# A change to a kernel

A Trainium2 kernel in raw Bass for eight cores. Each change is traced through the code before it is run; then its result is given, and at the end why.

## The inputs

From the reference program:

~~~python
kernel_name = 'mk_prb_d1_jaxref_1024_345941'
def setup_inputs(seed: int = 0):
    np.random.seed(seed)
    _w = jnp.asarray
    def _L0_attn_setup():
        import jax, jax.numpy as jnp
        import numpy as np
        from jax import lax
        D_MODEL = 1024
        N_HEADS = 8
        D_HEAD = 64
        D_INNER = N_HEADS * D_HEAD
        B, T = (4, 4096)
        LN_EPS = 1e-05
        NORM_EPS = 1e-12
        key = jax.random.key(seed)
        ks = jax.random.split(key, 6)
        s_proj = (2.0 / (D_MODEL + D_INNER)) ** 0.5
        x = jax.random.normal(ks[0], (B, T, D_MODEL), jnp.float32)
        Wq = jax.random.normal(ks[1], (D_MODEL, D_INNER), jnp.float32) * s_proj
        Wk = jax.random.normal(ks[2], (D_MODEL, D_INNER), jnp.float32) * s_proj
        Wv = jax.random.normal(ks[3], (D_MODEL, D_INNER), jnp.float32) * s_proj
        Wa = jax.random.normal(ks[4], (D_MODEL, D_INNER), jnp.float32) * s_proj
        ba = jnp.full((D_INNER,), 3.0, jnp.float32)
        Wo = jax.random.normal(ks[5], (D_INNER, D_MODEL), jnp.float32) * s_proj
        gamma = jnp.ones((D_MODEL,), jnp.float32)
        beta = jnp.zeros((D_MODEL,), jnp.float32)
        return {'x': x, 'Wq': Wq, 'Wk': Wk, 'Wv': Wv, 'Wa': Wa, 'ba': ba, 'Wo': Wo, 'gamma': gamma, 'beta': beta}
    _L0_attn_in = _L0_attn_setup()
    def _L0_ffn_setup():
        import jax, jax.numpy as jnp
        import numpy as np
        D_IN, D_HID = (1024, 4096)
        def _ternary(key, shape):
            return jax.random.randint(key, shape, -1, 2).astype(jnp.float32)
        def _tlin(x, w, s):
            return jnp.einsum('bsi,oi->bso', x, w) * s
        key = jax.random.key(seed)
        ks = jax.random.split(key, 12)
        inv = lambda fan: 1.0 / np.sqrt(fan).astype(np.float32)
        return {'x': jax.random.normal(ks[0], (4, 2048, D_IN), dtype=jnp.float32), 'w1_w': _ternary(ks[1], (D_HID, D_IN)), 'w1_s': jax.random.uniform(ks[2], (D_HID,), dtype=jnp.float32) * inv(D_IN), 'w2_w': _ternary(ks[3], (D_HID, D_IN)), 'w2_s': jax.random.uniform(ks[4], (D_HID,), dtype=jnp.float32) * inv(D_IN), 'h1_w': _ternary(ks[5], (D_HID, D_HID)), 'h1_s': jax.random.uniform(ks[6], (D_HID,), dtype=jnp.float32) * inv(D_HID), 'h2_w': _ternary(ks[7], (D_HID, D_HID)), 'h2_s': jax.random.uniform(ks[8], (D_HID,), dtype=jnp.float32) * inv(D_HID), 'w3_w': _ternary(ks[9], (D_IN, D_HID)), 'w3_s': jax.random.uniform(ks[10], (D_IN,), dtype=jnp.float32) * inv(D_HID)}
    _L0_ffn_in = _L0_ffn_setup()
    _d = {
        "L0_attn_x": _L0_attn_in["x"],
        "L0_attn_Wq": _L0_attn_in["Wq"],
        "L0_attn_Wk": _L0_attn_in["Wk"],
        "L0_attn_Wv": _L0_attn_in["Wv"],
        "L0_attn_Wa": _L0_attn_in["Wa"],
        "L0_attn_ba": _L0_attn_in["ba"],
        "L0_attn_Wo": _L0_attn_in["Wo"],
        "L0_attn_gamma": _L0_attn_in["gamma"],
        "L0_attn_beta": _L0_attn_in["beta"],
        "L0_ffn_w1_w": _L0_ffn_in["w1_w"],
        "L0_ffn_w1_s": _L0_ffn_in["w1_s"],
        "L0_ffn_w2_w": _L0_ffn_in["w2_w"],
        "L0_ffn_w2_s": _L0_ffn_in["w2_s"],
        "L0_ffn_h1_w": _L0_ffn_in["h1_w"],
        "L0_ffn_h1_s": _L0_ffn_in["h1_s"],
        "L0_ffn_h2_w": _L0_ffn_in["h2_w"],
        "L0_ffn_h2_s": _L0_ffn_in["h2_s"],
        "L0_ffn_w3_w": _L0_ffn_in["w3_w"],
        "L0_ffn_w3_s": _L0_ffn_in["w3_s"],
    }
    _x0 = _d["L0_attn_x"]
    _d["L0_attn_x"] = jax.random.normal(jax.random.fold_in(jax.random.key(seed), 1), (8, 2048, 1024), dtype=_x0.dtype)
    del _x0
    return _d
~~~

## The kernel

This version passes the check below. Parts that the changes do not touch are left out, as marked.

~~~python
import numpy as np
from contextlib import ExitStack
import concourse.bass as bass
import concourse.mybir as mybir
from concourse.bass_utils import run_bass_kernel_spmd
F32 = mybir.dt.float32
BF16 = mybir.dt.bfloat16
AF = mybir.ActivationFunctionType
ALU = mybir.AluOpType
NCORES = 8
D = 1024
DI = 512
DH = 4096
T = 2048
TH = T // 2
NT128 = TH // 128
NTT = TH // 512
NDC = D // 128
NIC = DI // 128
NHC = DH // 128
CHUNK = 128
NCH = TH // CHUNK
LN_EPS = 1e-5
CLAMP = 87.0
N_U = NHC * NTT
N_W = NDC * NTT
NKC = NHC // 2
LAYER_PAIRS = (NHC // 2, NHC // 2, NDC // 2)
LAYER_OFF = (0, NHC // 2, NHC)
N_P = NHC + NDC // 2
N_STEP = 7
AFTER_P1, AFTER_P2, AFTER_P6, AFTER_P5, AFTER_P7, AFTER_P3, AFTER_P4 = range(1, 8)
NSLOT = 8
RA11, RS1, RA21, RA12, RA22 = range(5)
RING_FREE = (AFTER_P6, AFTER_P5, AFTER_P7, AFTER_P3, AFTER_P4)
def ring_index(g, j):
    return 5 * g + 3 * (g // N_P + 1) + j
def slot(g, j):
    return ring_index(g, j) % NSLOT
def u_slot(h, j):
    return ((5 * N_P + 3) * h + j) % NSLOT
SLOT_LOADS = {}
# ... lines 43 to 46 left out
        SLOT_LOADS[_g, _j] = _n[slot(_g, _j)]
AT_INDEX = {ring_index(_g, _j): (_g, _j) for _g in range(2 * N_P) for _j in range(5)}
LAYER_IN = (dict(B11=0, B12=1, B21=2, B22=3, T1=4, T2=5, T3=1, T4=6),
            dict(B11=7, B12=8, B21=9, B22=10, T1=0, T2=2, T3=8, T4=5),
            dict(B11=4, B12=1, B21=3, B22=6, T1=7, T2=9, T3=1, T4=2))
LAYER_OUT = ((7, 8, 9, 10), (4, 1, 3, 6))
PIECES = ((0, 4), (4, 8), (8, 12), (12, 15), (15, 16))
NPC = len(PIECES)
U_ORDER = [i // 2 + NKC * (i % 2) for i in range(NHC)]
A_AT = (2, 4, 22, 24)
K_AT = (6, 8, 26, 28)
Q_AT = (10, 12, 30, 32)
V_AT = 14
SQ_AFTER, TK_AFTER, QK_AFTER = 3, 8, 3
SC_AT = 38
WO_AT = 47
T_AT = (44, 48, 52, 60)
S_AT = 58
SLOTS = N_U
G_INDEX = {}
for _k in range(SLOTS):
    for _p in range(NIC):
        for _name, _at in (("a", A_AT), ("k", K_AT), ("q", Q_AT)):
            if _k in (_at[_p], _at[_p] + 1):
                G_INDEX[_name, _p, _k - _at[_p]] = len(G_INDEX)
# ... lines 72 to 79 left out
N_G = len(G_INDEX)
PROJ = [("a", 0), ("a", 1), ("k", 0), ("k", 1), ("q", 0), ("q", 1),
        ("a", 2), ("a", 3), ("k", 2), ("k", 3), ("q", 2), ("q", 3)]
LN_STATS, LN_SCALE, LN_TURN, LN_BACK, LN_EVERY = 3, 4, 5, 6, 3
CONSTS = (("ban", NIC), ("gam", NDC), ("bet", NDC), ("s1c", NHC), ("s2c", NHC), ("hs1c", NHC),
          ("hs2c", NHC), ("s3c", NDC))
N_CONST = sum(_w for _, _w in CONSTS)
def build_program():
    nc = bass.Bass("TRN2", target_bir_lowering=False, dynamic_dma_scratch_size=8192)
    def din(name, shape):
        return nc.dram_tensor(name, shape, F32, kind="ExternalInput").ap()
# ... lines 91 to 103 left out
    out_d = nc.dram_tensor("out", [D, T], F32, kind="ExternalOutput").ap()
    res_d = nc.dram_tensor("res", [D, T], F32, kind="Internal").ap()
    with ExitStack() as ctx:
        def sem(name):
            return ctx.enter_context(nc.semaphore(name))
        def sems(name, n):
            return [sem(f"{name}{i}") for i in range(n)]
        def ps(name, shape, dt, c):
            return c.enter_context(nc.psum_tensor(name, shape, dt))
# ... lines 113 to 117 left out
        x_ld = sems("x_ld", 8)
# ... lines 119 to 124 left out
        ve_xe = sem("ve_xe")
# ... lines 126 to 130 left out
        pe_gate = sem("pe_gate")
        pe_u = sem("pe_u")
        ac_u = sem("ac_u")
        ve_u = sem("ve_u")
# ... lines 135 to 170 left out
        ve_out = sem("ve_out")
        out_st = sems("out_st", 8)
        top = nc.sbuf_base + (-nc.sbuf_base) % 32
        def sb(name, shape, dt):
            nonlocal top
            size = 4 if dt == F32 else 2
            for n in shape[1:]:
                size *= n
            t = nc.alloc_sbuf_tensor_at(name, shape, dt, offset=top)
            top += size + (-size) % 32
            return t
# ... lines 182 to 191 left out
        ban, gam, bet, s1c, s2c, hs1c, hs2c, s3c = (col[name] for name, _ in CONSTS)
# ... lines 193 to 199 left out
        save = [sb(f"save{i}", [128, 512], F32) for i in range(2)]
# ... lines 201 to 214 left out
        xn = sb("xn", [128, NDC * TH], BF16)
# ... lines 216 to 238 left out
        wv_at = top
        wv = sb("wv", [128, NIC * NDC * 128], BF16)
        top = wv_at
        wo = sb("wo", [128, NIC * D], BF16)
        top = region_at[10]
        xf_t = [sb(f"xf_t{i}", [128, 512], F32) for i in range(8)]
        top = region_at[0]
        res_t = [sb(f"res_t{i}", [128, 512], F32) for i in range(8)]
        with ExitStack() as c:
            pT_xn = [ps(f"pT_xn{i}", [128, 1024], BF16, c) for i in range(3)]
            pT_x2 = [ps(f"pT_x2{i}", [128, 1024], BF16, c) for i in range(3)]
        with ExitStack() as c:
            pu, pG, pH = [], [], []
            for i in range(2):
                pu.append(ps(f"pu{2 * i}", [128, 512], F32, c))
                pG.append(ps(f"pG{i}", [128, 512], F32, c))
                pu.append(ps(f"pu{2 * i + 1}", [128, 512], F32, c))
                pH.append(ps(f"pH{i}", [128, 512], F32, c))
        with ExitStack() as c:
            pTk = [None, None]
# ... lines 259 to 274 left out
        def cols(t, c, ti):
            return t[:, c * TH + ti * 512: c * TH + (ti + 1) * 512]
        def operand(st, name, c0, c1):
            return region[LAYER_IN[st][name]][:, c0 * 512:c1 * 512]
        def u_out(oc, ti):
            name = ("B11", "B12", "B21", "B22")[2 * (oc // NKC) + ti]
            return operand(0, name, oc % NKC, oc % NKC + 1)
        def tile_cols(t, tt):
            return t[:, :].rearrange("q (c t) -> q c t", t=TH)[:, :, tt * 128:(tt + 1) * 128]
        def wait_xn_evicted(e, g):
            if g >= NT128:
                e.wait_ge(ac_xe, g - NT128 // 2 + 1)
            elif g % 2 == 0:
                e.wait_ge(ve_xe, g // 2 + 1)
            else:
                e.wait_ge(ac_xe, g // 2 + 1)
        def wait_xn2_evicted(e, g):
            if g >= NT128:
                e.wait_ge(ac_x2, g - NT128 // 2 + 1)
            elif g % 2 == 0:
                e.wait_ge(ac_x2, g // 2 + 1)
            else:
                e.wait_ge(ve_x2, g // 2 + 1)
        def x_tile(g):
            return x_tm[g][:, :] if g < NT128 else x_tm[NT128 + g % 2][:, :]
        def ln_bank(g):
            return g % 3 if g < NT128 else 3
        def ln_tile_at(h, st, n, step):
            tt, r = divmod(n - step, LN_EVERY)
            return tt if h == 0 and st == 2 and r == 0 and 0 <= tt < NT128 else None
        def proj_loads(h, j):
            return 16 * (len(PROJ) // 2 * h + j // 2 + 1)
        def u_loads(h, i):
            return 16 * (len(range(i % 3, NHC, 3)) * h + i // 3 + 1)
        def sync_program(sp):
            def load_x(h, tt):
                g = NT128 * h + tt
                sp.dma_start(out=x_tile(g), in_=x_d[g * 128:(g + 1) * 128, :]).then_inc(x_ld[tt], 16)
            for tt in range(NT128):
                load_x(0, tt)
                if tt == 1:
                    sp.dma_start(out=cv[:, :], in_=cv_d[:, :]).then_inc(vec_ld, 16)
            for h in range(2):
                t0h = h * TH
                def rows(dram, dc, ti):
                    return dram[dc * 128:(dc + 1) * 128, t0h + ti * 512:t0h + (ti + 1) * 512]
                def load_xf(j):
                    if j == 0:
                        sp.wait_ge(ac_ci, NIC * (h + 1))
                    elif j == 4:
                        sp.wait_ge(pe_o, NCH * (h + 1))
                    elif j >= 8:
                        sp.wait_ge(res_st[j % 8], 16 * (2 * h + j // 8))
                    sp.dma_start(out=xf_t[j % 8][:, :], in_=rows(xf_d, j // NTT, j % NTT)
                                 ).then_inc(xf_ld[j % 8], 16)
                for j in range(8):
                    load_xf(j)
                for j in range(N_W):
                    sp.wait_ge(ve_wo, N_W * h + j + 1)
                    sp.dma_start(out=rows(res_d, j // NTT, j % NTT), in_=xf_t[j % 8][:, :]
                                 ).then_inc(res_st[j % 8], 16)
# ... lines 336 to 339 left out
                def load_res(c):
                    for q in range(4):
                        i = 4 * c + q
                        if i >= 8:
                            sp.wait_ge(out_st[i % 8], 16 * (2 * h + i // 8))
                        sp.dma_start(out=res_t[i % 8][:, :],
                                     in_=rows(res_d, c + LAYER_PAIRS[2] * (q // 2), q % 2)
                                     ).then_inc(rt_ld[i % 8], 16)
                def next_x(tt):
                    if h == 0:
                        if tt >= 2:
                            sp.wait_ge(ve_sc, NT128 + tt - 1)
                        load_x(1, tt)
# ... lines 353 to 358 left out
                for c in range(LAYER_PAIRS[2]):
                    sp.wait_ge(ve_out, N_W * h + 4 * (c + 1))
                    for q in range(4):
                        i = 4 * c + q
                        sp.dma_start(out=rows(out_d, c + LAYER_PAIRS[2] * (q // 2), q % 2),
                                     in_=res_t[i % 8][:, :]).then_inc(out_st[i % 8], 16)
                    if c == 0:
                        next_x(3)
# ... lines 367 to 374 left out
            for i in range(8):
                sp.wait_ge(out_st[i], 16 * 4)
        def gpsimd_program(gp):
            n = 0
            def done(op):
                nonlocal n
                op.then_inc(gp_const, 1)
                n += 1
                gp.wait_ge(gp_const, n)
            def load_u(h, i):
                k = N_U * h + 2 * i
                if i >= 3:
                    gp.wait_ge(pe_u, k - 4)
                gp.dma_start(out=w1b[3 * h + i % 3][:, :], in_=w1_d[U_ORDER[i]].rearrange("p c o -> p (c o)")
                             ).then_inc(u1_ld[i % 3], 16)
                gp.dma_start(out=w2b[3 * h + i % 3][:, :], in_=w2_d[U_ORDER[i]].rearrange("p c o -> p (c o)")
                             ).then_inc(u2_ld[i % 3], 16)
            def load_proj(h, j):
                name, p = PROJ[j]
                if j >= 2:
                    gp.wait_ge(pe_pj, N_G * h + G_INDEX[PROJ[j - 2] + (1,)] + 1)
                gp.dma_start(out=wp[j % 2][:, :], in_=proj_w[name][p].rearrange("q c o -> q (c o)")
                             ).then_inc(wp_ld[j % 2], 16)
            def load_weights(h, st, c, j):
                g = N_P * h + LAYER_OFF[st] + c
                before = ring_index(g, j) - NSLOT
                if before in AT_INDEX:
                    pg, pj = AT_INDEX[before]
                    gp.wait_ge(pe_w, N_STEP * pg + RING_FREE[pj])
                    if pj == RA11:
                        gp.wait_ge(ve_s4, pg + 1)
                elif before >= 0:
                    gp.wait_ge(pe_u, N_U * (h + 1))
                oc = c + (LAYER_PAIRS[st] if j in (RA21, RA22) else 0)
                k0 = NKC if j in (RA12, RA22) else 0
# ... lines 410 to 418 left out
            done(gp.memset(e2[:, :], 0.0))
            for p in range(NIC):
                done(gp.memset(S_bf[p][:, :], 0.0))
            done(gp.affine_select(out=ident_b[:, :], in_=ident_b[:, :], compare_op=ALU.not_equal,
                                  fill=1.0, base=0, pattern=[[-1, 128]], channel_multiplier=1))
            done(gp.affine_select(out=mask2[:, :], in_=mask2[:, :], compare_op=ALU.is_ge,
                                  fill=0.0, base=0, pattern=[[1, 128]], channel_multiplier=-1))
            done(gp.memset(e2[0:64, 0:64], 1.0))
            done(gp.memset(e2[64:128, 64:128], 1.0))
            load_u(0, 1)
            load_u(0, 2)
            for h in range(2):
                if h:
                    gp.wait_ge(pe_w, N_STEP * (N_P * h - 1))
                    load_u(h, 0)
                    load_u(h, 1)
                    load_u(h, 2)
                    gp.wait_ge(pe_w, N_STEP * (N_P * h - 1) + AFTER_P6)
                load_proj(h, 0)
                load_proj(h, 1)
                gp.dma_start(out=wv[:, :], in_=wv_d.rearrange("q c o -> q (c o)")).then_inc(wv_ld, 16)
                for i in range(3, NHC):
                    load_u(h, i)
                    for j in range(2, len(PROJ)):
                        name, p = PROJ[j - 2]
                        if 2 * i - 4 == {"a": A_AT, "k": K_AT, "q": Q_AT}[name][p] + 2:
                            load_proj(h, j)
                    if 2 * i - 4 == V_AT + NT128:
                        gp.wait_ge(pe_pj, N_G * h + G_INDEX["v", NT128 - 1] + 1)
                        gp.dma_start(out=wo[:, :], in_=wo_d.rearrange("q c o -> q (c o)")).then_inc(wo_ld, 16)
                    if i >= NHC - 8 and i % 2 == 0:
                        load_weights(h, 0, 0, (RA11, RA21, RA22, RA12)[(i - NHC + 8) // 2])
                for st in range(3):
                    for c in range(LAYER_PAIRS[st]):
                        for j in (RA11, RA21, RA12, RA22):
                            if st or c:
                                load_weights(h, st, c, j)
        def tensor_program(pe):
            def turn_tile(g):
                b = ln_bank(g)
                pe.wait_ge(ve_ln, g + 1)
                for src, dst, done in ((xn_tile[g % 2], pT_xn[b], pe_tx), (ln2_tile[g % 2], pT_x2[b], pe_t2)):
                    for dc in range(NDC):
                        op = pe.transpose(dst[:, dc * 128:(dc + 1) * 128],
                                          src[:, dc * 128:(dc + 1) * 128], ident_b[:, :])
                    op.then_inc(done, 1)
            def ln():
                for tt in range(NT128):
                    if tt >= 3:
                        wait_xn_evicted(pe, tt - 3)
                        wait_xn2_evicted(pe, tt - 3)
                    turn_tile(tt)
            def turn(h, st, n):
                tt = ln_tile_at(h, st, n, LN_TURN)
                if tt is not None:
                    if tt:
                        wait_xn_evicted(pe, NT128 + tt - 1)
                        wait_xn2_evicted(pe, NT128 + tt - 1)
                    turn_tile(NT128 + tt)
            def gate_and_value(h, k):
                i, ti, K = k // NTT, k % NTT, N_U * h + k
                if k >= 2:
                    pe.wait_ge(ve_u, K - 1)
                for wb, ld, bank, done in ((w1b[3 * h + i % 3], u1_ld[i % 3], pu[2 * (k % 2)], pe_gate),
                                           (w2b[3 * h + i % 3], u2_ld[i % 3], pu[2 * (k % 2) + 1], pe_u)):
                    pe.wait_ge(ld, u_loads(h, i))
                    for ic in range(NDC):
                        op = pe.matmul(bank[:, :], wb[:, ic * 128:(ic + 1) * 128], cols(xn, ic, ti),
                                       start=(ic == 0), stop=(ic == NDC - 1))
                    op.then_inc(done, 1)
            def bank_g(h, idx):
                n = N_G * h + idx
                if idx < 2:
                    if h:
                        pe.wait_ge(ve_out, N_W * h)
                else:
                    pe.wait_ge(ac_pj, n - 1)
                return n % 2
            def slots(h):
                for k in range(SLOTS):
                    gate_and_value(h, k)
                    for j, (name, p) in enumerate(PROJ):
                        at = {"a": A_AT, "k": K_AT, "q": Q_AT}[name][p]
                        if k in (at, at + 1):
                            ti = k - at
                            pe.wait_ge(wp_ld[j % 2], proj_loads(h, j))
                            bank = pG[bank_g(h, G_INDEX[name, p, ti])]
                            for ic in range(NDC):
                                op = pe.matmul(bank[:, :], wp[j % 2][:, ic * 128:(ic + 1) * 128],
# ... lines 508 to 592 left out
            def product(st, g, bank, block, of, start):
                w, b = ring[slot(g, block)], LAYER_IN[st][of]
                for kc in range(NKC):
                    op = pe.matmul(bank[:, :], w[:, kc * 128:(kc + 1) * 128],
                                   region[b][:, kc * 512:(kc + 1) * 512],
                                   start=(start and kc == 0), stop=True, skip_group_check=True)
                op.then_inc(pe_w, 1)
            def loaded(g, block):
                pe.wait_ge(w_ld[slot(g, block)], 16 * SLOT_LOADS[g, block])
            def layers(h):
                for st in range(3):
                    for c in range(LAYER_PAIRS[st]):
                        g = N_P * h + LAYER_OFF[st] + c
                        X, Y, Z = pX[g % 2], pY[g % 2], pZ[g % 2]
                        before = 3 * h + st
                        if c >= 2 and st < 2:
                            pe.wait_ge(ac_g, 4 * (NHC * h + LAYER_OFF[st] + c - 1))
                        elif c >= 2:
                            pe.wait_ge(ve_out, N_W * h + 4 * (c - 1))
                        elif st:
                            pe.wait_ge(ac_g, 4 * (NHC * h + LAYER_OFF[st] + c - 1))
                        elif c == 0:
                            pe.wait_ge(ve_u, N_U * (h + 1) - 1)
                        else:
                            pe.wait_ge(ve_wo, N_W * (h + 1))
                        loaded(g, RA11)
                        product(st, g, X, RA11, "B11", True)
                        turn(h, st, 7 * c)
                        loaded(g, RA12)
                        if st and c == 0:
                            pe.wait_ge(ac_g, 4 * (NHC * h + LAYER_OFF[st]))
                        product(st, g, Y, RA12, "B21", True)
                        turn(h, st, 7 * c + 1)
                        pe.wait_ge(ac_sv, 3 * g + 1)
                        pe.wait_ge(ve_s2, g + 1)
                        pe.wait_ge(ve_t["T2"], NPC * (before + 1))
                        product(st, g, X, RA11, "T2", False)
                        turn(h, st, 7 * c + 2)
                        pe.wait_ge(ve_s1, g + 1)
                        pe.wait_ge(ve_t["T1"], NPC * (before + 1))
                        product(st, g, Z, RS1, "T1", True)
                        turn(h, st, 7 * c + 3)
                        pe.wait_ge(ac_sv, 3 * g + 2)
                        pe.wait_ge(ve_s3, g + 1)
                        pe.wait_ge(ve_t["T3"], NPC * (before + 1))
                        product(st, g, X, RA21, "T3", False)
                        turn(h, st, 7 * c + 4)
                        pe.wait_ge(ac_sv, 3 * g + 3)
                        pe.wait_ge(ve_s4, g + 1)
                        product(st, g, Z, RA12, "B22", False)
                        turn(h, st, 7 * c + 5)
                        pe.wait_ge(ve_c, 3 * g + 2)
                        pe.wait_ge(ve_t["T4"], NPC * (before + 1))
                        loaded(g, RA22)
                        product(st, g, X, RA22, "T4", False)
                        turn(h, st, 7 * c + 6)
            pe.wait_ge(gp_const, 14)
            ln()
            for h in range(2):
                for g in range(NT128 * (h + 1) - 2, NT128 * (h + 1)):
                    wait_xn_evicted(pe, g)
                    wait_xn2_evicted(pe, g)
                if h:
                    pe.wait_ge(ve_out, N_W * h - 4)
                slots(h)
                layers(h)
        def vector_program(ve):
            ch = 0
            def chain(op):
                nonlocal ch
                op.then_inc(ve_ch, 1)
                ch += 1
            def ln_stats(g):
                xt, st_, mv = x_tile(g), stats[g % 3], mvcol[g % 3]
                ve.wait_ge(x_ld[g % NT128], 16 * (g // NT128 + 1))
                if g >= 3:
                    ve.wait_ge(ve_ln, g - 2)
                ve.bn_stats(st_[:, 0:6], xt[:, 0:512])
                chain(ve.bn_stats(st_[:, 6:12], xt[:, 512:1024]))
                ve.wait_ge(ve_ch, ch)
                ve.bn_aggr(mv[:, 0:2], st_[:, 0:12]).then_inc(ve_st, 1)
            def ln_scale(g):
                mv = mvcol[g % 3]
                ve.wait_ge(ac_rs, g + 1)
                if g >= 2:
                    ve.wait_ge(pe_t2, g - 1)
                ve.tensor_scalar(xn_tile[g % 2][:, :], x_tile(g), mv[:, 0:1], mv[:, 3:4],
                                 ALU.subtract, ALU.mult).then_inc(ve_sc, 1)
                ve.wait_ge(ve_sc, g + 1)
                ve.tensor_scalar(ln2_tile[g % 2][:, :], xn_tile[g % 2][:, :], mv[:, 7:8], None,
                                 ALU.mult).then_inc(ve_ln, 1)
            def ln():
                def back(tt):
                    if tt % 2 == 0:
                        ve.wait_ge(pe_tx, tt + 1)
                        ve.tensor_copy(tile_cols(xn, tt), pT_xn[tt % 3][:, :]).then_inc(ve_xe, 1)
                    else:
                        ve.wait_ge(pe_t2, tt + 1)
                        for dc in range(NDC):
                            op = ve.tensor_scalar(xn2[:, dc * TH + tt * 128: dc * TH + (tt + 1) * 128],
                                                  pT_x2[tt % 3][:, dc * 128:(dc + 1) * 128],
                                                  gam[:, dc:dc + 1], bet[:, dc:dc + 1], ALU.mult, ALU.add)
                        op.then_inc(ve_x2, 1)
                ln_stats(0)
                ln_stats(1)
                ve.wait_ge(vec_ld, 16)
                for tt in range(NT128):
                    ln_scale(tt)
                    if tt + 2 < NT128:
                        ln_stats(tt + 2)
                    if tt:
                        back(tt - 1)
                back(NT128 - 1)
            def ln_ahead(h, st, n):
                tt = ln_tile_at(h, st, n, LN_STATS)
                if tt is not None:
                    ln_stats(NT128 + tt)
                tt = ln_tile_at(h, st, n, LN_SCALE)
                if tt is not None:
                    ln_scale(NT128 + tt)
            def slots(h):
                for k in range(SLOTS):
                    for p in range(NIC):
# ... lines 716 to 726 left out
                        if k == K_AT[p] + SQ_AFTER:
                            ve.wait_ge(ac_pj, N_G * h + G_INDEX["k", p, 1] + 1)
                            ve.tensor_tensor(k2[par][:, :], k_sb[par][:, :], k_sb[par][:, :],
                                             ALU.mult).then_inc(ve_k2, 1)
                        if k == K_AT[p] + SQ_AFTER + 3:
                            ve.wait_ge(ac_pj, N_G * h + G_INDEX["sq", p, 1] + 1)
                            ve.tensor_tensor(k_sb[par][:, :], k_sb[par][:, :], rn[par][:, :],
                                             ALU.mult).then_inc(ve_kn, 1)
                            ve.wait_ge(ve_kn, e + 1)
                            ve.wait_ge(ac_ci, e + 1)
                            ve.tensor_tensor(k_sb[par][:, :], k_sb[par][:, :], cinv[par][:, :],
                                             ALU.mult).then_inc(ve_kd, 1)
                        if k == K_AT[p] + SQ_AFTER + 4:
                            ve.wait_ge(ve_kd, e + 1)
                            ve.tensor_tensor(kr[par][:, :].rearrange("q (n c) -> q n c", c=CHUNK),
                                             k_sb[par][:, :].rearrange("q (n c) -> q n c", c=CHUNK),
                                             cend[p][:, :].unsqueeze(2).broadcast_to([128, NCH, CHUNK]),
                                             ALU.mult).then_inc(ve_kr, 1)
                        if k == Q_AT[p] + QK_AFTER:
                            ve.wait_ge(ac_pj, N_G * h + G_INDEX["q", p, 1] + 1)
                            ve.tensor_tensor(q_sb[p][:, :], q_sb[p][:, :], ktm[p][:, :],
                                             ALU.mult).then_inc(ve_qd, 1)
                        half = k - Q_AT[p] - QK_AFTER - 1
                        if half in (0, 1):
# ... lines 751 to 768 left out
                    for j in range(2 * (k - WO_AT - 1), 2 * (k - WO_AT - 1) + 2):
                        if 0 <= j < N_W:
                            xt = xf_t[j % 8][:, :]
                            ve.wait_ge(pe_wo, N_W * h + j + 1)
                            ve.wait_ge(ve_xf, N_W * h + j + 1)
                            ve.scalar_tensor_tensor(xt, (pG[0], pG[1], pH[0], pH[1])[j % 4][:, :], 0.0, xt,
                                                    ALU.bypass, ALU.add).then_inc(ve_wo, 1)
                    for j in range(2 * (k - WO_AT), 2 * (k - WO_AT) + 2):
                        if 0 <= j < N_W:
                            xt = xf_t[j % 8][:, :]
                            ve.wait_ge(xf_ld[j % 8], 16 * (2 * h + j // 8 + 1))
                            ve.tensor_tensor(xt, xt, cols(xn, j // NTT, j % NTT), ALU.add).then_inc(ve_xf, 1)
                    for q in range(NPC - 1):
                        for n, name in enumerate(("T1", "T2", "T3", "T4")):
                            if k == T_AT[q] + n:
                                if q == 0 and n == 0:
                                    ve.wait_ge(ac_pj, N_G * (h + 1))
                                if q == 0 and name == "T4":
                                    ve.wait_ge(pe_o, NCH * (h + 1))
                                ve.wait_ge(ve_u, N_U * h + 4 * PIECES[q][1])
                                act_sum(h, 0, name, q)
                    if k == S_AT:
                        sums_ahead(N_P * h)
                    oc, ti, K = U_ORDER[k // NTT], k % NTT, N_U * h + k
                    if h and oc < NKC and oc % 2 == 0 and ti == 0:
                        ve.wait_ge(out_st[oc // 2], 16 * 2 * h)
                    ve.wait_ge(ac_u, K + 1)
                    ve.wait_ge(pe_u, K + 1)
                    ve.scalar_tensor_tensor(u_out(oc, ti), pu[2 * (k % 2) + 1][:, :], s2c[:, oc:oc + 1],
                                            save[k % 2][:, :], ALU.mult, ALU.mult).then_inc(ve_u, 1)
                ve.wait_ge(ve_u, N_U * (h + 1))
                for name in ("T1", "T2", "T3", "T4"):
                    act_sum(h, 0, name, NPC - 1)
            def act_sum(h, st, name, q):
                c0, c1 = PIECES[q]
                n = NPC * (3 * h + st) + q + 1
                if name == "T1":
                    op = ve.tensor_tensor(operand(st, "T1", c0, c1), operand(st, "B12", c0, c1),
                                          operand(st, "B11", c0, c1), ALU.subtract)
                elif name == "T2":
                    ve.wait_ge(ve_t["T1"], n)
                    op = ve.tensor_tensor(operand(st, "T2", c0, c1), operand(st, "B22", c0, c1),
                                          operand(st, "T1", c0, c1), ALU.subtract)
                elif name == "T3":
                    ve.wait_ge(ve_t["T1"], n)
                    op = ve.tensor_tensor(operand(st, "T3", c0, c1), operand(st, "B22", c0, c1),
                                          operand(st, "B12", c0, c1), ALU.subtract)
                else:
                    ve.wait_ge(ve_t["T2"], n)
                    op = ve.tensor_tensor(operand(st, "T4", c0, c1), operand(st, "B21", c0, c1),
                                          operand(st, "T2", c0, c1), ALU.subtract)
                op.then_inc(ve_t[name], 1)
            def loaded(g, block):
                ve.wait_ge(w_ld[slot(g, block)], 16 * SLOT_LOADS[g, block])
            def sums_ahead(g):
                before = ring_index(g, RS1) - NSLOT
                if before in AT_INDEX:
                    pg, pj = AT_INDEX[before]
                    ve.wait_ge(pe_w, N_STEP * pg + RING_FREE[pj])
                elif before >= 0:
                    ve.wait_ge(pe_u, N_U * (g // N_P + 1))
                a11, s1, a21, a22 = (ring[slot(g, j)][:, :] for j in (RA11, RS1, RA21, RA22))
                loaded(g, RA21)
                loaded(g, RA22)
                ve.tensor_tensor(s1, a21, a22, ALU.add).then_inc(ve_s1, 1)
                loaded(g, RA11)
                ve.tensor_tensor(a21, a11, a21, ALU.subtract).then_inc(ve_s3, 1)
            def layers(h):
                for st in range(3):
                    for c in range(LAYER_PAIRS[st]):
                        g = N_P * h + LAYER_OFF[st] + c
                        X, Y, Z = pX[g % 2], pY[g % 2], pZ[g % 2]
# ... lines 841 to 843 left out
                        def to_output(bank, q):
                            i = 4 * c + q
                            t = res_t[i % 8][:, :]
                            ve.wait_ge(rt_ld[i % 8], 16 * (2 * h + i // 8 + 1))
                            ve.scalar_tensor_tensor(t, bank, s3c[:, oc[q // 2]:oc[q // 2] + 1], t,
                                                    ALU.mult, ALU.add).then_inc(ve_out, 1)
# ... lines 850 to 901 left out
                        if last:
                            ve.wait_ge(ac_g, 4 * (NHC * h + LAYER_OFF[st] + c) + 4)
                            for name in ("T1", "T2", "T3", "T4"):
                                act_sum(h, st + 1, name, NPC - 1)
            ve.wait_ge(gp_const, 14)
            ln()
            ve.tensor_scalar(ban[:, :], ban[:, :], -1.0, None, ALU.mult).then_inc(ve_ban, 1)
            for h in range(2):
                slots(h)
                layers(h)
        def scalar_program(ac):
            ch = 0
            def chain(op):
                nonlocal ch
                op.then_inc(ac_ch, 1)
                ch += 1
                ac.wait_ge(ac_ch, ch)
            def ln_front(g):
                mv = mvcol[g % 3]
                ac.wait_ge(ve_st, g + 1)
                chain(ac.activation(mv[:, 2:3], mv[:, 1:2], AF.Ln, bias=cc[:, 0:1]))
                chain(ac.activation(mv[:, 3:4], mv[:, 2:3], AF.Exp, scale=-0.5))
                chain(ac.activation(mv[:, 4:5], mv[:, 2:3], AF.Exp, scale=-1.0))
                chain(ac.activation(mv[:, 6:7], mv[:, 1:2], AF.Ln, bias=cc[:, 0:1],
                                    scale=mv[:, 4:5]))
                ac.activation(mv[:, 7:8], mv[:, 6:7], AF.Exp, scale=-0.5).then_inc(ac_rs, 1)
            def xn_back(g):
                ac.wait_ge(pe_tx, g + 1)
                ac.copy(tile_cols(xn, g % NT128), pT_xn[ln_bank(g)][:, :]).then_inc(ac_xe, 1)
            def xn2_back(g):
                ac.wait_ge(pe_t2, g + 1)
                for dc in range(NDC):
                    t0 = dc * TH + g % NT128 * 128
                    op = ac.activation(xn2[:, t0:t0 + 128], pT_x2[ln_bank(g)][:, dc * 128:(dc + 1) * 128],
                                       AF.Identity, bias=bet[:, dc:dc + 1], scale=gam[:, dc:dc + 1])
                op.then_inc(ac_x2, 1)
            def ln():
                def back(tt):
                    if tt % 2:
                        xn_back(tt)
                    else:
                        xn2_back(tt)
                ln_front(0)
                ln_front(1)
                ac.wait_ge(vec_ld, 16)
                for tt in range(NT128):
                    if tt + 2 < NT128:
                        ln_front(tt + 2)
                    if tt:
                        back(tt - 1)
                back(NT128 - 1)
            def ln_ahead(h, st, n):
                tt = ln_tile_at(h, st, n, LN_STATS)
                if tt is not None:
                    ln_front(NT128 + tt)
                tt = ln_tile_at(h, st, n, LN_BACK)
                if tt is not None:
                    xn_back(NT128 + tt)
                    xn2_back(NT128 + tt)
            def slots(h):
                def piece(*name):
                    idx = G_INDEX[name]
                    ac.wait_ge(pe_pj, N_G * h + idx + 1)
                    return pG[idx % 2][:, :]
                for k in range(SLOTS):
                    for p in range(NIC):
                        e, par = NIC * h + p, p % 2
                        ti = k - A_AT[p] - 1
                        if ti in (0, 1):
                            ac.activation(tsc[par][:, ti * 512:(ti + 1) * 512], piece("a", p, ti), AF.Exp,
                                          bias=ban[:, p:p + 1], scale=-1.0).then_inc(ac_pj, 1)
                        ti = k - K_AT[p] - 1
                        if ti in (0, 1):
# ... lines 975 to 984 left out
                    for p in range(NIC):
                        ti = k - K_AT[p] - SQ_AFTER - 1
                        if ti in (0, 1):
                            bank = piece("sq", p, ti)
                            chain(ac.activation(bank, bank, AF.Ln, bias=cc[:, 1:2]))
                            ac.activation(rn[p % 2][:, ti * 512:(ti + 1) * 512], bank, AF.Exp,
                                          scale=-0.5).then_inc(ac_pj, 1)
                    for p in range(NIC):
                        if k == K_AT[p] + TK_AFTER + 1:
# ... lines 994 to 996 left out
                    for p in range(NIC):
# ... lines 998 to 1001 left out
                        if k == A_AT[p] + 4:
                            ac.wait_ge(ve_scan, e + 1)
                            ac.activation(ktm[p][:, :], tsc[par][:, :], AF.Exp, scale=-1.0)
                            ends = tsc[par][:, :].rearrange("q (n c) -> q n c", c=CHUNK)[:, :, CHUNK - 1]
                            ac.activation(cend[p][:, :], ends, AF.Exp, scale=-1.0).then_inc(ac_ce, 1)
                        if k == A_AT[p] + 6:
                            ac.wait_ge(ve_cl, e + 1)
                            if p >= 2:
                                ac.wait_ge(pe_pj, N_G * h + G_INDEX["tk", p - 2] + 1)
                            ac.activation(cinv[par][:, :], tsc[par][:, :], AF.Exp).then_inc(ac_ci, 1)
                    n = k - SC_AT - 1
                    if 0 <= n < NCH:
                        ac.wait_ge(pe_o, NCH * h + n + 1)
                        ac.copy(o_sb[:, :].rearrange("q (p t) -> q p t", t=TH)[:, :, n * CHUNK:(n + 1) * CHUNK],
                                pH[n % 2][:, :].rearrange("q (p c) -> q p c", c=CHUNK)).then_inc(ac_o, 1)
                    oc, K = U_ORDER[k // NTT], N_U * h + k
                    if k >= 2:
                        ac.wait_ge(ve_u, K - 1)
                    elif h and k == 0:
                        ac.wait_ge(ve_out, N_W * h)
                    ac.wait_ge(pe_gate, K + 1)
                    ac.activation(save[k % 2][:, :], pu[2 * (k % 2)][:, :], AF.Silu,
                                  scale=s1c[:, oc:oc + 1]).then_inc(ac_u, 1)
            def layers(h):
                for st in range(3):
                    for c in range(LAYER_PAIRS[st]):
                        g = N_P * h + LAYER_OFF[st] + c
                        X, Y, Z = pX[g % 2], pY[g % 2], pZ[g % 2]
                        def gelu(src, q):
                            oc = c + (NKC if q >= 2 else 0)
                            ac.activation(region[LAYER_OUT[st][q]][:, c * 512:(c + 1) * 512], src, AF.Gelu,
                                          scale=layer_scale[st][:, oc:oc + 1]).then_inc(ac_g, 1)
                        ac.wait_ge(pe_w, N_STEP * g + AFTER_P1)
                        if st == 2 and c:
                            ac.wait_ge(ve_out, N_W * h + 4 * c)
                        elif st or c:
                            ac.wait_ge(ac_g, 4 * (NHC * h + LAYER_OFF[st] + c) - 2)
                        ac.copy(save[0][:, :], X[:, :]).then_inc(ac_sv, 1)
                        ln_ahead(h, st, 7 * c)
                        if st < 2:
                            if st == 0 and c == 0:
                                for j in range(8):
                                    ac.wait_ge(res_st[j], 16 * 2 * (h + 1))
                            ac.wait_ge(ve_c, 3 * g + 1)
                            gelu(Y[:, :], 0)
                        ln_ahead(h, st, 7 * c + 1)
                        ac.wait_ge(pe_w, N_STEP * g + AFTER_P6)
                        if st == 0 and c == 0:
                            ac.wait_ge(ve_u, N_U * (h + 1))
                        else:
                            ac.wait_ge(ve_c, 3 * g)
                        ac.copy(save[1][:, :], X[:, :]).then_inc(ac_sv, 1)
                        ln_ahead(h, st, 7 * c + 2)
                        ac.wait_ge(pe_w, N_STEP * g + AFTER_P5)
                        ac.wait_ge(ve_c, 3 * g + 1)
                        ac.copy(save[0][:, :], Z[:, :]).then_inc(ac_sv, 1)
                        for n in range(7 * c + 3, 7 * c + 7):
                            ln_ahead(h, st, n)
                        if st < 2:
                            ac.wait_ge(ve_c, 3 * g + 2)
                            gelu(save[0][:, :], 3)
                            ac.wait_ge(ve_c, 3 * g + 3)
                            gelu(Z[:, :], 1)
                            ac.wait_ge(pe_w, N_STEP * g + AFTER_P4)
                            gelu(X[:, :], 2)
# ... lines 1067 to 1081 left out
    def blocks(a, k, n):
        return np.ascontiguousarray(np.asarray(a).reshape(k, 128, n, 128).transpose(2, 1, 0, 3))
# ... lines 1084 to 1111 left out
~~~

## The check

Each version is built for the chip and then run in the instruction-level simulator with its race detector on. The run must end, and the outputs must be finite and agree with the reference within bounds. A version can fail by a data race, a semaphore race, a deadlock, NaN or inf, wrong values, a read of memory that it has not written, or a refusal by the build. The simulator fills memory that was never written with NaN and refuses most reads of bytes that still belong to an earlier tile.

## Change 1, to the kernel above

~~~diff
--- before.py
+++ after.py
@@ -53,13 +53,17 @@
 PIECES = ((0, 4), (4, 8), (8, 12), (12, 15), (15, 16))
 NPC = len(PIECES)
 U_ORDER = [i // 2 + NKC * (i % 2) for i in range(NHC)]
-A_AT = (2, 4, 22, 24)
-K_AT = (6, 8, 26, 28)
-Q_AT = (10, 12, 30, 32)
-V_AT = 14
+U_UNIT = [(i, ti) for ti in range(NTT) for i in range(3)]
+U_UNIT += [(i, ti) for i in range(3, NHC) for ti in range(NTT)]
+U_DONE = [max(k for k, u in enumerate(U_UNIT) if u[0] == i) + 1 for i in range(NHC)]
+EARLY = 3
+A_AT = (3, 5, 23, 25)
+K_AT = (7, 9, 27, 29)
+Q_AT = (11, 13, 31, 33)
+V_AT = 15
 SQ_AFTER, TK_AFTER, QK_AFTER = 3, 8, 3
-SC_AT = 38
-WO_AT = 47
+SC_AT = 39
+WO_AT = 48
 T_AT = (44, 48, 52, 60)
 S_AT = 58
 SLOTS = N_U
@@ -245,8 +249,12 @@
         top = region_at[0]
         res_t = [sb(f"res_t{i}", [128, 512], F32) for i in range(8)]
         with ExitStack() as c:
-            pT_xn = [ps(f"pT_xn{i}", [128, 1024], BF16, c) for i in range(3)]
-            pT_x2 = [ps(f"pT_x2{i}", [128, 1024], BF16, c) for i in range(3)]
+            pT_xn, pT_x2 = [], []
+            for i in range(2):
+                ps(f"gapd{i}", [128, 512], F32, c)
+                pT_xn.append(ps(f"pT_xn{i}", [128, 1024], BF16, c))
+                ps(f"gape{i}", [128, 512], F32, c)
+                pT_x2.append(ps(f"pT_x2{i}", [128, 1024], BF16, c))
         with ExitStack() as c:
             pu, pG, pH = [], [], []
             for i in range(2):
@@ -298,7 +306,7 @@
         def x_tile(g):
             return x_tm[g][:, :] if g < NT128 else x_tm[NT128 + g % 2][:, :]
         def ln_bank(g):
-            return g % 3 if g < NT128 else 3
+            return g % 2 if g < NT128 else 2
         def ln_tile_at(h, st, n, step):
             tt, r = divmod(n - step, LN_EVERY)
             return tt if h == 0 and st == 2 and r == 0 and 0 <= tt < NT128 else None
@@ -382,9 +390,8 @@
                 n += 1
                 gp.wait_ge(gp_const, n)
             def load_u(h, i):
-                k = N_U * h + 2 * i
                 if i >= 3:
-                    gp.wait_ge(pe_u, k - 4)
+                    gp.wait_ge(pe_u, N_U * h + U_DONE[i - 3])
                 gp.dma_start(out=w1b[3 * h + i % 3][:, :], in_=w1_d[U_ORDER[i]].rearrange("p c o -> p (c o)")
                              ).then_inc(u1_ld[i % 3], 16)
                 gp.dma_start(out=w2b[3 * h + i % 3][:, :], in_=w2_d[U_ORDER[i]].rearrange("p c o -> p (c o)")
@@ -425,8 +432,11 @@
                                   fill=0.0, base=0, pattern=[[1, 128]], channel_multiplier=-1))
             done(gp.memset(e2[0:64, 0:64], 1.0))
             done(gp.memset(e2[64:128, 64:128], 1.0))
+            gp.wait_ge(x_ld[4], 16)
             load_u(0, 1)
+            gp.wait_ge(x_ld[5], 16)
             load_u(0, 2)
+            gp.wait_ge(x_ld[7], 16)
             for h in range(2):
                 if h:
                     gp.wait_ge(pe_w, N_STEP * (N_P * h - 1))
@@ -463,11 +473,22 @@
                                           src[:, dc * 128:(dc + 1) * 128], ident_b[:, :])
                     op.then_inc(done, 1)
             def ln():
-                for tt in range(NT128):
-                    if tt >= 3:
-                        wait_xn_evicted(pe, tt - 3)
-                        wait_xn2_evicted(pe, tt - 3)
+                def turn(tt):
+                    if tt >= 2:
+                        wait_xn_evicted(pe, tt - 2)
+                        wait_xn2_evicted(pe, tt - 2)
                     turn_tile(tt)
+                for tt in range(4):
+                    turn(tt)
+                wait_xn_evicted(pe, 2)
+                wait_xn_evicted(pe, 3)
+                gate_and_value(0, 0)
+                turn(4)
+                gate_and_value(0, 1)
+                turn(5)
+                turn(6)
+                gate_and_value(0, 2)
+                turn(7)
             def turn(h, st, n):
                 tt = ln_tile_at(h, st, n, LN_TURN)
                 if tt is not None:
@@ -476,7 +497,7 @@
                         wait_xn2_evicted(pe, NT128 + tt - 1)
                     turn_tile(NT128 + tt)
             def gate_and_value(h, k):
-                i, ti, K = k // NTT, k % NTT, N_U * h + k
+                (i, ti), K = U_UNIT[k], N_U * h + k
                 if k >= 2:
                     pe.wait_ge(ve_u, K - 1)
                 for wb, ld, bank, done in ((w1b[3 * h + i % 3], u1_ld[i % 3], pu[2 * (k % 2)], pe_gate),
@@ -491,11 +512,15 @@
                 if idx < 2:
                     if h:
                         pe.wait_ge(ve_out, N_W * h)
+                    else:
+                        for g in (NT128 - 2, NT128 - 1):
+                            wait_xn_evicted(pe, g)
+                            wait_xn2_evicted(pe, g)
                 else:
                     pe.wait_ge(ac_pj, n - 1)
                 return n % 2
             def slots(h):
-                for k in range(SLOTS):
+                for k in range(0 if h else EARLY, SLOTS):
                     gate_and_value(h, k)
                     for j, (name, p) in enumerate(PROJ):
                         at = {"a": A_AT, "k": K_AT, "q": Q_AT}[name][p]
@@ -651,8 +676,8 @@
             for h in range(2):
                 for g in range(NT128 * (h + 1) - 2, NT128 * (h + 1)):
                     wait_xn_evicted(pe, g)
-                    wait_xn2_evicted(pe, g)
                 if h:
+                    wait_xn2_evicted(pe, NT128 * (h + 1) - 1)
                     pe.wait_ge(ve_out, N_W * h - 4)
                 slots(h)
                 layers(h)
@@ -681,16 +706,24 @@
                 ve.wait_ge(ve_sc, g + 1)
                 ve.tensor_scalar(ln2_tile[g % 2][:, :], xn_tile[g % 2][:, :], mv[:, 7:8], None,
                                  ALU.mult).then_inc(ve_ln, 1)
+            def gated(h, k):
+                oc, ti, K = U_ORDER[U_UNIT[k][0]], U_UNIT[k][1], N_U * h + k
+                if h and oc < NKC and oc % 2 == 0 and ti == 0:
+                    ve.wait_ge(out_st[oc // 2], 16 * 2 * h)
+                ve.wait_ge(ac_u, K + 1)
+                ve.wait_ge(pe_u, K + 1)
+                ve.scalar_tensor_tensor(u_out(oc, ti), pu[2 * (k % 2) + 1][:, :], s2c[:, oc:oc + 1],
+                                        save[k % 2][:, :], ALU.mult, ALU.mult).then_inc(ve_u, 1)
             def ln():
                 def back(tt):
                     if tt % 2 == 0:
                         ve.wait_ge(pe_tx, tt + 1)
-                        ve.tensor_copy(tile_cols(xn, tt), pT_xn[tt % 3][:, :]).then_inc(ve_xe, 1)
+                        ve.tensor_copy(tile_cols(xn, tt), pT_xn[tt % 2][:, :]).then_inc(ve_xe, 1)
                     else:
                         ve.wait_ge(pe_t2, tt + 1)
                         for dc in range(NDC):
                             op = ve.tensor_scalar(xn2[:, dc * TH + tt * 128: dc * TH + (tt + 1) * 128],
-                                                  pT_x2[tt % 3][:, dc * 128:(dc + 1) * 128],
+                                                  pT_x2[tt % 2][:, dc * 128:(dc + 1) * 128],
                                                   gam[:, dc:dc + 1], bet[:, dc:dc + 1], ALU.mult, ALU.add)
                         op.then_inc(ve_x2, 1)
                 ln_stats(0)
@@ -702,6 +735,8 @@
                         ln_stats(tt + 2)
                     if tt:
                         back(tt - 1)
+                    if tt >= NT128 - EARLY:
+                        gated(0, tt - NT128 + EARLY)
                 back(NT128 - 1)
             def ln_ahead(h, st, n):
                 tt = ln_tile_at(h, st, n, LN_STATS)
@@ -789,13 +824,8 @@
                                 act_sum(h, 0, name, q)
                     if k == S_AT:
                         sums_ahead(N_P * h)
-                    oc, ti, K = U_ORDER[k // NTT], k % NTT, N_U * h + k
-                    if h and oc < NKC and oc % 2 == 0 and ti == 0:
-                        ve.wait_ge(out_st[oc // 2], 16 * 2 * h)
-                    ve.wait_ge(ac_u, K + 1)
-                    ve.wait_ge(pe_u, K + 1)
-                    ve.scalar_tensor_tensor(u_out(oc, ti), pu[2 * (k % 2) + 1][:, :], s2c[:, oc:oc + 1],
-                                            save[k % 2][:, :], ALU.mult, ALU.mult).then_inc(ve_u, 1)
+                    if h or k >= EARLY:
+                        gated(h, k)
                 ve.wait_ge(ve_u, N_U * (h + 1))
                 for name in ("T1", "T2", "T3", "T4"):
                     act_sum(h, 0, name, NPC - 1)
@@ -935,6 +965,15 @@
                     op = ac.activation(xn2[:, t0:t0 + 128], pT_x2[ln_bank(g)][:, dc * 128:(dc + 1) * 128],
                                        AF.Identity, bias=bet[:, dc:dc + 1], scale=gam[:, dc:dc + 1])
                 op.then_inc(ac_x2, 1)
+            def silu(h, k):
+                oc, K = U_ORDER[U_UNIT[k][0]], N_U * h + k
+                if k >= 2:
+                    ac.wait_ge(ve_u, K - 1)
+                elif h and k == 0:
+                    ac.wait_ge(ve_out, N_W * h)
+                ac.wait_ge(pe_gate, K + 1)
+                ac.activation(save[k % 2][:, :], pu[2 * (k % 2)][:, :], AF.Silu,
+                              scale=s1c[:, oc:oc + 1]).then_inc(ac_u, 1)
             def ln():
                 def back(tt):
                     if tt % 2:
@@ -949,6 +988,8 @@
                         ln_front(tt + 2)
                     if tt:
                         back(tt - 1)
+                    if tt >= NT128 - EARLY:
+                        silu(0, tt - NT128 + EARLY)
                 back(NT128 - 1)
             def ln_ahead(h, st, n):
                 tt = ln_tile_at(h, st, n, LN_STATS)
@@ -1014,14 +1055,8 @@
                         ac.wait_ge(pe_o, NCH * h + n + 1)
                         ac.copy(o_sb[:, :].rearrange("q (p t) -> q p t", t=TH)[:, :, n * CHUNK:(n + 1) * CHUNK],
                                 pH[n % 2][:, :].rearrange("q (p c) -> q p c", c=CHUNK)).then_inc(ac_o, 1)
-                    oc, K = U_ORDER[k // NTT], N_U * h + k
-                    if k >= 2:
-                        ac.wait_ge(ve_u, K - 1)
-                    elif h and k == 0:
-                        ac.wait_ge(ve_out, N_W * h)
-                    ac.wait_ge(pe_gate, K + 1)
-                    ac.activation(save[k % 2][:, :], pu[2 * (k % 2)][:, :], AF.Silu,
-                                  scale=s1c[:, oc:oc + 1]).then_inc(ac_u, 1)
+                    if h or k >= EARLY:
+                        silu(h, k)
             def layers(h):
                 for st in range(3):
                     for c in range(LAYER_PAIRS[st]):
~~~

### Trace

1. The diff, in order.
 - Constants: `U_UNIT`, `U_DONE` and `EARLY = 3` are new. `A_AT`, `K_AT`, `Q_AT`, `V_AT`, `SC_AT` and `WO_AT` each move up by 1. `T_AT` and `S_AT` stay.
 - PSUM: `pT_xn` and `pT_x2` drop to two banks each, with `gapd`/`gape` fillers between them. `ln_bank` becomes `g % 2`, or 2 for the second half.
 - gpsimd: `load_u` waits `pe_u` at `U_DONE[i - 3]`. Three `x_ld` waits are added.
 - PE: `ln()` interleaves gate units 0..2 with the turns. `gate_and_value` uses `U_UNIT`. `bank_g` takes over the xn2 waits for h=0, and `slots` starts at 3 for h=0.
 - Vector: `gated` is factored out and called in `ln` for tt = 5, 6, 7. Evictions use `tt % 2`.
 - Scalar: `silu` is factored out and placed the same way.

2. PSUM banks. Order of allocation: gapd0=0, pT_xn0=1, gape0=2, pT_x20=3, gapd1=4, pT_xn1=5, gape1=6, pT_x21=7. The second scope gives pu0=0, pG0=1, pu1=2, pH0=3, pu2=4, pG1=5, pu3=6, pH1=7. Do early gate matmuls share a bank with transposes or their evictions? No: the pu tensors sit exactly in the filler banks 0, 2, 4 and 6. The Trainium skill's bank × quadrant collision rule is therefore respected here. Index 2 for the second half needs an entry appended in the left-out lines 259 to 274; the old index 3 followed a list of three in the same way.

3. Units. `U_UNIT` = (0,0),(1,0),(2,0),(0,1),(1,1),(2,1),(3,0),(3,1)... The length is 6 + 58 = 64 = `N_U`. `U_DONE` = 4, 5, 6, 8, 10, ... Is `w1b[0]` overwritten while unit 3 still needs it? `load_u(0,3)` waits `pe_u` ≥ 4, which is unit 3 done. `load_u(0,6)` waits 8, the same as the old 2·6−4. Closed.

4. Does unit 0 read xn before it is written? It uses ti=0, tiles 0..3. PE waits `wait_xn_evicted(pe, 2)` (`ve_xe` ≥ 2: tiles 0, 2) and `(pe, 3)` (`ac_xe` ≥ 2: tiles 1, 3). Unit 3 uses tiles 4..7 and comes after the waits on 6 and 7 ahead of `slots(0)`. Both are covered.

5. Does the interleaved LN deadlock?
 - Vector at tt=5: scale5 (`pe_t2` ≥ 4), stats7, back4 (turn 4, after gate 0), then `gated(0,0)`, which needs `ac_u` 1.
 - Scalar at tt=5: front7, back4, silu0 on `pe_gate` 1.
 - PE: gate 0 needs back2 and back3, which Vector and Scalar reach at tt=3 and tt=4. Turn 4 needs `ve_ln` 5, given at tt=4.
 - Vector at tt=6: back5 needs turn 5, which follows gate 1 and needs tile 3 evicted (done). Then gated1.
 - PE: turn 6 needs tile 4 evicted; gate 2 waits `ve_u` ≥ 1; turn 7 needs tile 5 evicted.
 - Vector at tt=7: back6, gated2, back7.
 The LN phase runs through. Unit 0's weights need `load_u(0, 0)`, which is not in the printed lines and presumably lies in 410 to 418.

6. Removed xn2 waits. For h=0, `bank_g` with idx 0 and 1 waits xn and xn2 for tiles 6 and 7 before the first projection at k=3. Counts 4 on each semaphore cover all eight tiles and also free banks 1 and 5. For h=1, `wait_xn2_evicted(pe, 15)` is `ac_x2` ≥ 12 = 4 + 8. Both halves are covered.

7. Early `gated` writes `u_out` while LN still runs: oc 0, 16 and 1, which is region 0 bytes 0..2047 and region 2 bytes 0..1023. Whether those alias LN inputs is in left-out address lines, so this stays open.

8. Added `x_ld` waits on gpsimd: `x_ld[4]`, `[5]` and `[7]` at 16, each met by the first-half load, which sync issues with no dependence on gpsimd. The second-half increments come only after PE has used what gpsimd loads after those waits. No cycle and no mixed increments.

9. Consumers of the moved `*_AT` constants. The gpsimd loop is not in the diff: `if 2 * i - 4 == {"a": A_AT, "k": K_AT, "q": Q_AT}[name][p] + 2: load_proj(h, j)`. Does it still fire? Before: `A_AT[0]` + 2 = 4, met at i = 4, calling `load_proj(h, 2)`. After: `A_AT[0]` + 2 = 5, while 2i − 4 for i = 3..31 is 2, 4, 6, ..., 58, always even. All the new values are odd (3, 5, 23, 25; 7, 9, 27, 29; 11, 13, 31, 33), so each plus 2 is odd. The equality never holds for any j from 2 to 11. Only `load_proj(h, 0)` and `load_proj(h, 1)` are issued.

10. The same parity hits `if 2 * i - 4 == V_AT + NT128`: 15 + 8 = 23 is odd, so `wo` is never loaded and `wo_ld` is never incremented in the printed loop. The old 14 + 8 = 22 was met at i = 13.

11. Following PE. At k=3,4 j=0 waits `wp_ld[0]` ≥ `proj_loads(0,0)` = 16: met. At k=5,6 j=1 waits `wp_ld[1]` ≥ 16: met. At k=7 `gate_and_value(0, 7)` issues (`pe_u` reaches 8), then j=2, ("k",0), waits `wp_ld[0]` ≥ `proj_loads(0,2)` = 16·(0+1+1) = 32. The semaphore stands at 16. Could another line raise it? `load_proj` is its printed incrementer. The next calls are for h=1, behind `gp.wait_ge(pe_w, N_STEP * (N_P * h - 1))`, which needs PE to pass the first half's layers.

12. Meanwhile gpsimd does `load_u(0,6)` at `pe_u` ≥ 8, then `load_u(0,7)` waits for `U_DONE[4]` = 10, which PE never reaches. Vector and Scalar stop on `pe_u`, `pe_gate` or `pe_pj` counts, and sync stops on later counts. Nothing can move.

13. Ranking. The parity mismatch of steps 9 to 12 stops every schedule at slot 7 of the first half. The open aliasing point in step 7 is earlier but only possible: printed lines show no conflict, and the earliest bytes would match the oldest tiles. `T_AT` left unshifted matters only later. The forecast is a hang, with PE waiting for projection weights that are never loaded.

Verdict before the run: it deadlocks (chance of passing: 3 in 100).

### Result

The version deadlocked.

~~~text
DeadlockException: Deadlock detected!
simulate(): machine quiescent with 5 timeline(s) still parked — deadlock:
  Core 0: PL waits for PE, PE waits for PL.
  Core 0: PL is stuck at I-466 (EventSemaphore, just before kernel.py:395): pe_u (Sem130) is 8 and must be >= 10. PE I-1661 (Matmult, kernel.py:507) would add 1, but comes 28 instructions after I-1633, where PE is stuck; 119 more instructions would add to it.
  Core 0: PE is stuck at I-1633 (EventSemaphore, just before kernel.py:532): wp_ld0 (Sem133) is 16 and must be >= 32. PL I-868 (DMACopy, kernel.py:403) would add 16, but comes 402 instructions after I-466, where PL is stuck.
  Core 0: SP is stuck at I-166 (EventSemaphore, just before kernel.py:336): ac_ci (Sem143) is 0 and must be >= 4. ACT I-17738 (Activation, kernel.py:1052) would add 1, but comes 8 instructions after I-17730, where ACT is stuck; 7 more instructions would add to it.
  Core 0: DVE is stuck at I-14809 (EventSemaphore, just before kernel.py:715): ac_u (Sem131) is 8 and must be >= 9. ACT I-17734 (Activation, kernel.py:975) would add 1, but comes 4 instructions after I-17730, where ACT is stuck; 119 more instructions would add to it.
  Core 0: ACT is stuck at I-17730 (EventSemaphore, just before kernel.py:1019): pe_pj (Sem137) is 4 and must be >= 5. PE I-1642 (Matmult, kernel.py:532) would add 1, but comes 9 instructions after I-1633, where PE is stuck; 83 more instructions would add to it.
~~~

## Trying a fix

Step 9 found it: PE's `wp_ld0` is 16 and must be >= 32 because `load_proj(0, 2)` is never issued; Pool's `pe_u` 8 against 10 is step 12's consequence. Step 10's `wo` test has the same parity fault. Both tests must accept odd slots.

~~~diff
--- before.py
+++ after.py
@@ -452,7 +452,7 @@
                     for j in range(2, len(PROJ)):
                         name, p = PROJ[j - 2]
-                        if 2 * i - 4 == {"a": A_AT, "k": K_AT, "q": Q_AT}[name][p] + 2:
+                        if i - 2 == ({"a": A_AT, "k": K_AT, "q": Q_AT}[name][p] + 2) // 2:
                             load_proj(h, j)
-                    if 2 * i - 4 == V_AT + NT128:
+                    if i - 2 == (V_AT + NT128) // 2:
                         gp.wait_ge(pe_pj, N_G * h + G_INDEX["v", NT128 - 1] + 1)
                         gp.dma_start(out=wo[:, :], in_=wo_d.rearrange("q c o -> q (c o)")).then_inc(wo_ld, 16)
~~~

The tests now fire at i = 4 to 9 and 14 to 17, and at 13 for `wo`, as before the change. Each `pe_pj` wait needs only gate weights already issued, so no cycle forms. The main risk was hidden by the hang: attention and `wo` work ends one slot later, while `T_AT`, `S_AT` and the `load_weights` slots stay. Left-out address lines may alias those buffers, and a race would follow. The rest of the order holds, so passing is more likely. Chance of passing: 66 in 100.

The patched version passed the check.

The run confirms that both loads now fire and that the moved schedule runs through in the simulator; the patched version was not run on a chip. The aliasing race that the forecast called hidden did not show; it was a guess at left-out address lines. "Each `pe_pj` wait needs only gate weights already issued" is false: it needs projection weights too, also issued earlier. The patch cures the fault and gives up nothing. The `wo` hunk was not tested alone.

## Why change 1 failed

A load placed by an equality on a loop index is issued only if some value that the index takes meets the equality. The rule comes from the code. Before the change every position that these tests read was even, as `2 * i - 4` always is, so each test was met once; nothing else tied the positions to that parity. A chip would hang too (not run), since the missing increment is never issued.

The trace in hindsight. The forecast was right, and by the real cause. Step 9 decided it, and steps 11 and 12 named the exact waits of PE and gpsimd. Step 12 is false in one phrase, "Vector and Scalar stop on `pe_u`, `pe_gate` or `pe_pj` counts": DVE is parked on `ac_u`, while ACT is on `pe_pj`. Step 10's missing `wo` load is real, was not reached in the failing run, and is gone in the patched version. The pass settles, for the simulator, step 7's aliasing doubt and step 13's unshifted `T_AT`. Steps 2, 5 and 7 leaned on left-out lines for the appended bank, `load_u(0, 0)` and region addresses. Step 13's "earliest bytes would match the oldest tiles" was a guess.

To carry over. When a change shifts schedule constants, evaluate every unchanged equality that consumes them over its loop's actual values; a one-slot shift against an expression that steps by two can silently drop every load it guards.
